# A change to a kernel

A Trainium2 kernel in raw Bass. Each change is traced through the code before it is run; then its result is given, and at the end why.

## The inputs

From the reference program:

~~~python
kernel_name = 'mk_seq_preln_d1_jaxref_r8_3629d3'
~~~

The reference program's inputs, by name, type and shape:

~~~text
L0_attn_x: float32 [8, 512, 128]
L0_attn_norm_w: float32 [128]
L0_attn_W_in: float32 [512, 128]
L0_attn_conv_w: float32 [256, 1, 4]
L0_attn_conv_b: float32 [256]
L0_attn_W_dt: float32 [256, 256]
L0_attn_b_dt: float32 [256]
L0_attn_W_B: float32 [16, 256]
L0_attn_W_C: float32 [16, 256]
L0_attn_A_log: float32 [256, 16]
L0_attn_D_param: float32 [256]
L0_attn_W_out: float32 [128, 256]
L0_attn_residual_scale: float32 []
L0_ffn_Wg: float32 [128, 16]
L0_ffn_w1: float32 [16, 128, 512]
L0_ffn_w2: float32 [16, 512, 128]
~~~

## The kernel

This version passes the check below. Parts that the changes do not touch are left out, as marked.

~~~python
from contextlib import ExitStack
import concourse.bass as bass
from concourse import mybir
ALU = mybir.AluOpType
ACT = mybir.ActivationFunctionType
AX_X = mybir.AxisListType.X
F32 = mybir.dt.float32
BF16 = mybir.dt.bfloat16
I32 = mybir.dt.int32
P = 128
SEG = 10
SLOT = SEG + 1
SPW = 6
HALF = 3
WIN = SPW * SEG
COLS = WIN + 1
TAPS = 4
GRID = WIN + TAPS
# ... lines 19 to 27 left out
def mamba_moe(nc, x, norm_w, W_in, conv_w, conv_b, W_dt, b_dt, W_B, W_C, A_log, D_param, W_out,
              residual_scale, Wg, w1, w2, out):
    B, T, DM = x.shape
    DI, NST = A_log.shape
    E, _, F = w1.shape
    H = DI // P
    RH = NST * B
    ROWS = H * RH
    NSEG = (T + SEG - 1) // SEG
# ... lines 37 to 39 left out
    NT = TOK // P
# ... lines 41 to 43 left out
    assert DM == P and TILES * P == 512 and CAP == 256 and NWIN == 9 and B * SEG * H == 160
    BS = B * SEG
# ... lines 46 to 48 left out
    SQC = H * NST + 1
    CP0 = 8
    CGRP = [(0, 6), (6, CP0)]
    NP = NST - CP0
    WHOLE = [0, 1, 2, 3, 4, 5, 6, 7, 15, 16, 17, 18, 19, 20, 30, 31]
    HALVES = [k for k in range(H * NST) if k not in WHOLE]
    PARTS = 3
    BROW = 2 * 32 + 1
    with ExitStack() as ctx:
# ... lines 58 to 63 left out
        b_d = dram("b_d", (NWIN, SPW, NST, BS))
# ... lines 65 to 67 left out
        b0_d = dram("b0_d", (NST, B))
# ... lines 69 to 83 left out
        asc = sb("asc", [P, H, NST])
# ... lines 85 to 101 left out
        z = sb("z", [P, H * NST * B * WIN])
        h = sb("h", [P, RING, ROWS * SLOT])
        scr = sb("scr", [P, RING * (NST + NP) * BS])
        bb = scr[:, 0:RING * NST * BS].rearrange("p (r c) -> p r c", r=RING)
        cc4 = scr[:, RING * NST * BS:].rearrange("p (r c) -> p r c", r=RING)
# ... lines 107 to 127 left out
        bsb = sb("bsb", [P, SPW, B, SEG])
        b0b = sb("b0b", [P, NST, B])
        cs = sb("cs", [NST, SPW * BS])
# ... lines 131 to 147 left out
            return ps[:, k, :]
        def bankc(k):
            return ps[:, k, 0:B * COLS]
        def upper_half(t):
            return t.bitcast(BF16).rearrange("p (c two) -> p c two", two=2)[:, :, 1]
        def region(G):
            if G % 2:
                return ps[:, 2, :]
            return ps[:, 0:2, :].rearrange("p k c -> p (k c)")
        sq_b = sqb[:].rearrange("p (b r) -> p b r", r=SQC)
        sq_r = sqb[:].rearrange("p (b r) -> p r b", r=SQC)
        zrow = z[:].rearrange("p (r b t) -> p r b t", r=H * NST, b=B)
        zall = z[:].rearrange("p (r t) -> p r t", t=WIN)
        nat = z[:, 0:18 * P].rearrange("p (k c) -> p k c", c=P)
        win_n = z[:, 18 * P:22 * P].rearrange("p (k c) -> p k c", c=P)
        ld_tap = sem("ld_tap"); ld_small = sem("ld_small"); ld_cb = sem("ld_cb"); ld_wd = sem("ld_wd"); ld_wo = sem("ld_wo")
        ld_bc = sem("ld_bc"); ld_x0 = sem("ld_x0"); ld_x1 = sem("ld_x1"); ld_x = sem("ld_x"); ld_xx = sem("ld_xx")
        ld_bb = [sem(f"ld_bb{r}") for r in range(RING)]; ld_b0 = sem("ld_b0")
        ld_cc = [sem(f"ld_cc{r}") for r in range(RING)]
        ld_cd = [sem(f"ld_cd{r}") for r in range(2)]; st_c0 = sem("st_c0"); ld_cq = sem("ld_cq"); st_cd = sem("st_cd")
        st_b = sem("st_b"); st_c = sem("st_c"); st_b0 = sem("st_b0"); st_xx = sem("st_xx")
        st_x1 = sem("st_x1"); st_lg = sem("st_lg")
        const_pool = sem("const_pool"); const_dve = sem("const_dve"); asc_s = sem("asc_s")
        taps_a = sem("taps_a"); taps_v = sem("taps_v"); wtr_done = sem("wtr_done"); nwh_s = sem("nwh_s")
        w_x0 = sem("w_x0"); w_x1 = sem("w_x1"); w_rest = sem("w_rest"); w_out = sem("w_out")
        ln_first = sem("ln_first")
        rs_s = sem("rs_s"); da_zero = sem("da_zero")
        ln_stat = sem("ln_stat"); ln_small = sem("ln_small"); xx_made = sem("xx_made"); xn_ready = sem("xn_ready")
        xT_done = sem("xT_done"); xnT_ready = sem("xnT_ready")
        xh_done = sem("xh_done"); th_done = sem("th_done"); cb_split = sem("cb_split"); g_done = sem("g_done"); tg_done = sem("tg_done")
        xc_ready = sem("xc_ready"); sg_made = sem("sg_made")
        dt_done = sem("dt_done"); bc_done = sem("bc_done"); dt_read = sem("dt_read");
        ln_step = sem("ln_step"); dt_step = sem("dt_step")
        cs_ready = sem("cs_ready"); cs_split = sem("cs_split"); bsb_ready = sem("bsb_ready"); b0_ready = sem("b0_ready")
        u_done = sem("u_done")
        tanh_done = sem("tanh_done")
        exp_done = sem("exp_done"); bm_done = sem("bm_done"); gscan = sem("gscan")
        sq_done = sem("sq_done"); nrm_done = sem("nrm_done")
        s8_ready = sem("s8_ready"); fac_done = sem("fac_done")
        rec_done = sem("rec_done")
        h0_ready = sem("h0_ready"); cb_done = sem("cb_done"); cm_done = sem("cm_done"); cp_done = sem("cp_done")
        y_done = sem("y_done"); yg_done = sem("yg_done"); pre_done = sem("pre_done")
        last_root = sem("last_root"); h2_last = sem("h2_last"); op_done = sem("op_done"); x1_done = sem("x1_done"); st2_done = sem("st2_done")
        rstd2_done = sem("rstd2_done"); h2_ready = sem("h2_ready"); h2T_done = sem("h2T_done")
        h2T_ready = sem("h2T_ready"); lg_done = sem("lg_done"); lg_ready = sem("lg_ready")
        stat_step = sem("stat_step"); stat2_step = sem("stat2_step")
        N_SMALL = 5
        LAST_SEGS = NSEG - SPW * (NWIN - 1)
        LS = NSEG - 1
        LAST_STEPS = T - SEG * LS
        assert LAST_STEPS == 2
        last_done = sem("last_done"); cp_last = sem("cp_last")
        def steps(S):
            return LAST_STEPS if S == LS else SEG
        def residual(o):
            return (xx, xnb) if o == NWIN - 1 else (xxr, h2b)
        def turned(o):
            return xnT_h2 if o == NWIN - 1 else h2T
        def logits(o):
            return lg_last if o == NWIN - 1 else lgb
        def lg_place(o):
            if o < NWIN - 2:
                return YB, LCOL
            return (PB, CBANK[0])[o - NWIN + 2], 0
        def place_of(S):
            return S // SPW, S % SPW
        xnT_h2 = xnT[:].rearrange("p b t -> p (b t)").rearrange("p (i m) -> p i m", m=P)
        lg_last = thx[:, 1, 0:TILES * E].rearrange("p (i e) -> p i e", e=E)
        rstd_last = lnp[:, 0, :]
        dAf = scr[:]
        hf_ = h[:].rearrange("p r c -> p (r c)")
        NS = E * CT
        def take(area, start, *shape):
            n = 1
            for d in shape:
                n *= d
            flat = area[:, start:start + n]
            names = "abcd"[:len(shape)]
            pat = " ".join(names)
            sizes = {c: d for c, d in zip(names, shape)}
# ... lines 228 to 233 stand in the diff
        w1s, o = take(z, o, WR, F)
        w2s, o = take(z, o, WR, FC, DM)
        ohlo, o = take(z, o, NT * P // 2)
        ohlo = ohlo.bitcast(BF16).rearrange("p (q l k) -> p q l k", l=P, k=LOK)
        iofull, o = take(z, o, LOK * P // 2)
        iofull = iofull.bitcast(BF16).rearrange("p (l k) -> p l k", k=LOK)
        iot, o = take(z, o, NT * NS // 2)
        iot = iot.bitcast(BF16).rearrange("p (c k) -> p c k", k=NT)
        hTs, o = take(hf_, 0, 2, FC, CAP)
        xTs, o = take(hf_, o, 2, CAP)
        ohhi, o = take(hf_, o, NT * NS // 2)
        ohhi = ohhi.bitcast(BF16).rearrange("p (c k) -> p c k", k=NT)
        idw, o = take(hf_, o, NT * NS)
        idw = idw.bitcast(BF16).rearrange("p (f c k) -> p f c k", f=2, c=NS)
        gtw, o = take(hf_, o, NT * NS * 3 // 2)
        gtw = gtw.bitcast(BF16).rearrange("p (f c k) -> p f c k", f=3, c=NS)
        o = 0
        lga, o = take(dAf, o, NT * E)
        em, o = take(dAf, o, NT * E)
        ex, o = take(dAf, o, NT * E)
        cand, o = take(dAf, o, NT * E)
        def half(o, n):
            t, o = take(dAf, o, n // 2)
            return t.bitcast(BF16), o
        ohe, o = half(o, NT * E)
        eq, o = half(o, NT * E)
        pick, o = half(o, NT * E)
        iomk, o = half(o, NT * E)
        iome, o = half(o, NT * E)
        cum, o = take(dAf, o, NT * E)
        keep, o = take(dAf, o, NT * E)
        mx, o = take(dAf, o, NT)
        im, o = half(o, NT)
        loc, o = take(dAf, o, NT)
        upper, o = take(dAf, o, NT)
        tile_no, o = half(o, NT)
        lo, o = half(o, NT)
        se, o = take(dAf, o, NT)
        gw, o = take(dAf, o, NT)
        part1, o = take(dAf, o, 1)
        place, o = half(o, NT)
        held, o = take(dAf, o, NS)
        gparts, o = take(dAf, o, 3 * NT // 2)
        gparts = gparts.bitcast(BF16).rearrange("p (f k) -> p f k", f=3)
        iol, o = take(dAf, o, P)
        empty, o = take(dAf, o, NS)
        gs, o = take(dAf, o, NS)
        tot = bst[:].rearrange("p i c -> p (i c)")[:, 0:E]
        totp = bst2[:].rearrange("p i c -> p (i c)")[:, 0:E]
        sidx = sb("sidx", [P, NS], I32)
        gidx = sb("gidx", [P, NS], I32)
        row0 = sb("row0", [P, 1], I32)
        PRE, SLOTS, GATES = 0, 6, 7
        ld_lg = sem("ld_lg")
        ld_w1 = [sem(f"ld_w1{k}") for k in range(WR)]
        ld_w2 = [sem(f"ld_w2{k}") for k in range(WR)]
        iol_ready = sem("iol_ready"); full_ready = sem("full_ready")
        gathered = [sem(f"gathered{k}") for k in range(E)]
        scattered = sem("scattered"); row0_ready = sem("row0_ready"); first_gather = sem("first_gather")
        rt = sem("rt"); em_ready = sem("em_ready"); ex_done = sem("ex_done")
        tot_ready = sem("tot_ready"); pre_mm = sem("pre_mm"); pre_read = sem("pre_read")
        hi_ready = sem("hi_ready"); lo_ready = sem("lo_ready"); places_in = sem("places_in"); parts_in = sem("parts_in")
        gtw_done = sem("gtw_done"); slots_done = sem("slots_done"); gates_done = sem("gates_done")
        gs_ready = sem("gs_ready"); idx_ready = sem("idx_ready")
        xeT_done = sem("xeT_done"); xeT_ready = sem("xeT_ready"); up_done = sem("up_done")
        relu_a = sem("relu_a"); relu_b = sem("relu_b"); down_done = sem("down_done")
        fin_made = sem("fin_made")
        def sp_tail(sp):
            sp.wait_ge(exp_done, NG * NSEG)
            def load_w1(e, k):
                sp.dma_start(w1s[:, k, :], w1[bass.ds(e, 1)].rearrange("o m f -> (o m) f")).then_inc(ld_w1[k], 16)
            def load_w2(e, k):
                sp.dma_start(w2s[:, k], w2[bass.ds(e, 1)].rearrange("o (c p) m -> (o p) c m", p=P)).then_inc(ld_w2[k], 16)
            for e in range(WR):
                load_w1(e, e)
                load_w2(e, e)
            for e in range(E - WR):
                sp.wait_ge(up_done, 2 * (e + 1))
                load_w1(e + WR, e % WR)
                sp.wait_ge(down_done, e + 1)
                load_w2(e + WR, e % WR)
            sp.wait_ge(scattered, 16 * NS)
        def pool_tail(pool):
            def gather(e):
                for t in range(CT):
                    i = CT * e + t
                    pool.indirect_dma_start(xs[:, e, t, :], None, rows_d,
                                            bass.IndirectOffsetOnAxis(ap=gidx[:, i:i + 1], axis=0),
                                            bounds_check=TOK - 1, oob_is_err=False).then_inc(gathered[e], 16)
            def scatter(e):
                for t in range(CT):
                    i = CT * e + t
                    pool.indirect_dma_start(outr, bass.IndirectOffsetOnAxis(ap=sidx[:, i:i + 1], axis=0),
                                            xs[:, e, t, DM:2 * DM], None,
                                            bounds_check=TOK - 1, oob_is_err=False).then_inc(scattered, 16)
            pool.wait_ge(exp_done, NG * NSEG)
            pool.wait_ge(row0_ready, 1)
            pool.wait_ge(h2_ready, NWIN - 1)
            pool.indirect_dma_start(xs[:, E - 1, CT - 1, :], None, rows_d[0:WIN * (NWIN - 2)],
                                    bass.IndirectOffsetOnAxis(ap=row0[:, 0:1], axis=0),
                                    bounds_check=WIN * (NWIN - 2) - 1, oob_is_err=False).then_inc(first_gather, 16)
            pool.wait_ge(first_gather, 16)
            pool.wait_ge(st_x1, 96 * NWIN)
            pool.wait_ge(idx_ready, 1)
# ... lines 338 to 348 stand in the diff
            act.wait_ge(em_ready, 1)
            act.activation(ex, em, ACT.Exp).then_inc(ex_done, 1)
            for m in range(2):
                k0, k1 = m * NT // 2, (m + 1) * NT // 2
                act.wait_ge(hi_ready, m + 1)
                act.activation(idw[:, 0, :, k0:k1], ohhi[:, :, k0:k1], ACT.Identity, scale=part1).then_inc(parts_in, 1)
            def turn_in(e, q):
                act.wait_ge(xeT_done, e + 1)
                at_least(act, up_done, 2 * (e - 1))
                act.copy(xTs[:, q, :], ps[:, q, 0:CAP]).then_inc(xeT_ready, 1)
            def relu(e, q):
                act.wait_ge(up_done, 2 * e + 1)
                at_least(act, down_done, e - 1)
                act.activation(hTs[:, q, 0:2].rearrange("p c s -> p (c s)"), ps[:, 2 + 2 * q, :],
                               ACT.Relu).then_inc(relu_a, 1)
            turn_in(0, 0)
            for e in range(1, E):
                turn_in(e, e % 2)
                relu(e - 1, (e - 1) % 2)
            relu(E - 1, (E - 1) % 2)
        def route_step(dve, n):
            def step(ins):
                n[0] += 1
                ins.then_inc(rt, 1)
                dve.wait_ge(rt, n[0])
            return step
        def route_consts(dve, n):
            step = route_step(dve, n)
            dve.tensor_copy(part1, sidx[:, 0:1])
            dve.memset(keep, 1.0)
            dve.tensor_copy(iol, iota_i[:]).then_inc(iol_ready, 1)
            dve.wait_ge(iol_ready, 1)
            step(dve.memset(keep.rearrange("p (e k) -> p e k", k=NT)[:, :, 0], 0.0))
            dve.tensor_scalar(iomk.rearrange("p (k e) -> p k e", e=E), iol[:, 0:E].unsqueeze(1).to_broadcast([P, NT, E]),
                              float(-E), None, ALU.add)
            dve.tensor_scalar(iome.rearrange("p (e k) -> p e k", k=NT), iol[:, 0:E].unsqueeze(2).to_broadcast([P, E, NT]),
                              float(-E), None, ALU.add)
            dve.tensor_copy(place, iol[:, 0:NT])
            step(dve.tensor_scalar(iot, iol[:, 0:NS].unsqueeze(2).to_broadcast([P, NS, NT]), float(-NS), None, ALU.add))
        def dve_tail(dve, n):
            v3 = lambda t: t.rearrange("p (k e) -> p k e", e=E)
            e3 = lambda t: t.rearrange("p (e k) -> p e k", k=NT)
            step = route_step(dve, n)
            dve.wait_ge(ld_lg, 16)
            step(dve.tensor_reduce(mx, v3(lga), AX_X, ALU.max))
            step(dve.tensor_tensor(v3(eq), v3(lga), mx.unsqueeze(2).to_broadcast([P, NT, E]), ALU.is_equal))
            step(dve.tensor_tensor(pick, eq, iomk, ALU.mult))
            step(dve.tensor_reduce(im, v3(pick), AX_X, ALU.min))
            step(dve.tensor_tensor(e3(ohe), e3(iome), im.unsqueeze(1).to_broadcast([P, E, NT]), ALU.is_equal))
            step(dve.tensor_tensor_scan(cum, keep, ohe, 0.0, ALU.mult, ALU.add))
            dve.tensor_copy(tot, e3(cum)[:, :, NT - 1]).then_inc(tot_ready, 1)
            dve.tensor_tensor(v3(em), v3(lga), mx.unsqueeze(2).to_broadcast([P, NT, E]), ALU.subtract).then_inc(em_ready, 1)
            dve.wait_ge(pre_mm, 1)
            dve.tensor_scalar(totp, ps[:, PRE, 0:E], -1.0, None, ALU.add).then_inc(pre_read, 1)
            dve.wait_ge(pre_read, 1)
            step(dve.tensor_tensor(e3(cand), e3(cum), totp.unsqueeze(2).to_broadcast([P, E, NT]), ALU.add))
            step(dve.tensor_tensor(cum, cand, ohe, ALU.mult))
            step(dve.tensor_reduce(loc, e3(cum).rearrange("p e k -> p k e"), AX_X, ALU.add))
            step(dve.tensor_scalar(upper, loc, float(P), None, ALU.is_ge))
            dve.scalar_tensor_tensor(out=tile_no, in0=im, scalar=float(CT), in1=upper, op0=ALU.mult, op1=ALU.add)
            step(dve.scalar_tensor_tensor(out=lo, in0=upper, scalar=float(-P), in1=loc, op0=ALU.mult, op1=ALU.add))
            dve.wait_ge(full_ready, 1)
            for m in range(2):
                k0, k1 = m * NT // 2, (m + 1) * NT // 2
                dve.tensor_tensor(ohhi[:, :, k0:k1], iot[:, :, k0:k1], tile_no[:, k0:k1].unsqueeze(1).to_broadcast([P, NS, NT // 2]),
                                  ALU.is_equal).then_inc(hi_ready, 1)
                dve.wait_ge(hi_ready, m + 1)
                dve.tensor_tensor(idw[:, 1, :, k0:k1], ohhi[:, :, k0:k1], place[:, k0:k1].unsqueeze(1).to_broadcast([P, NS, NT // 2]),
                                  ALU.mult).then_inc(places_in, 1)
                for q in range(k0 // LOK, k1 // LOK):
                    dve.tensor_tensor(ohlo[:, q], iofull, lo[:, q * LOK:(q + 1) * LOK].unsqueeze(1).to_broadcast([P, P, LOK]),
                                      ALU.is_equal).then_inc(lo_ready, 1)
            dve.wait_ge(slots_done, 1)
            step(dve.tensor_reduce(held, ps[:, SLOTS, 0:2 * NS].rearrange("p (f c) -> p c f", c=NS), AX_X, ALU.add))
            dve.tensor_scalar(gidx[:], held, float(-NT), 0.0, ALU.add, ALU.max).then_inc(idx_ready, 1)
            dve.wait_ge(ex_done, 1)
            step(dve.tensor_reduce(se, v3(ex), AX_X, ALU.add))
            step(dve.reciprocal(gw, se))
            for f in range(3):
                step(dve.tensor_copy(gparts[:, f, :], gw))
# ... lines 429 to 440 left out
            def take_out(e):
# ... lines 442 to 448 left out
                ins.then_inc(fin_made, 1)
# ... lines 450 to 460 left out
        def pe_tail(pe):
# ... lines 462 to 497 left out
            def down(e, k):
# ... lines 499 to 502 left out
                at_least(pe, fin_made, e - 1)
# ... lines 504 to 528 left out
        def _(sp):
# ... lines 530 to 540 left out
            sp.dma_start(z[0:NST, 14 * P:16 * P], W_C).then_inc(ld_bc, 16)
            sp.dma_start(z[32:32 + NST, 14 * P:16 * P], W_B).then_inc(ld_bc, 16)
            sp.dma_start(z[:, 16 * P:18 * P], W_out).then_inc(ld_wo, 16)
            sp.dma_start(wg_s[:], Wg).then_inc(ld_wo, 16)
            for q in range(2):
                sp.dma_start(xxr[q * GRID:(q + 1) * GRID, :, :], xq[q, WIN - 3:WIN - 3 + GRID]).then_inc(ld_x1, 16)
# ... lines 547 to 549 left out
            def store_b(v):
                sp.wait_ge(bsb_ready, v + 1)
                sp.dma_start(b_d[v].rearrange("s n c -> n s c"),
                             bsb[32:32 + NST].rearrange("p s b t -> p s (b t)")).then_inc(st_b, 16)
            def store_c(v):
# ... lines 555 to 557 left out
                sp.dma_start(c_d[v].rearrange("s n c -> n s c"),
                             cs[CP0:NST].rearrange("p (s c) -> p s c", c=BS)).then_inc(st_c, 16)
# ... lines 560 to 566 left out
            def spread_b(S):
# ... lines 568 to 570 left out
                sp.dma_start(bb[:, S % RING, :], b_d[w, s].rearrange("(o n) c -> o (n c)", o=1)
                             .to_broadcast([P, NST * BS])).then_inc(ld_bb[S % RING], 16)
# ... lines 573 to 584 left out
            def load_x(v):
                sp.wait_ge(xx_made, 1 if v == 2 else v)
                sp.wait_ge(xn_ready, 1 if v == 2 else v)
                t0 = WIN * v - 3
# ... lines 589 to 595 left out
            def store_out(o, n):
# ... lines 597 to 601 left out
                for buf, dst, width, c0 in ((nrm2, rows_d, 2 * DM, 0), (res, rows_d, 2 * DM, DM), (res, outr, DM, 0)):
                    for q in range(2):
                        d = dst[bass.ds(WIN * o + q * T, (TILES - 1) * 2 * T + n), c0:c0 + DM]
# ... lines 605 to 607 left out
            def store_lg(o, n):
                sp.wait_ge(lg_ready, o + 1)
                for q in range(2):
                    d = lg_d[bass.ds(WIN * o + q * T, (TILES - 1) * 2 * T + n), :]
# ... lines 612 to 617 left out
            sp.dma_start(b0_d, b0s[32:32 + NST, :]).then_inc(st_b0, 16)
            store_b(0)
            sp.wait_ge(st_b0, 16)
            sp.dma_start(b0b[:].rearrange("p n b -> p (n b)"),
                         b0_d.rearrange("(o n) b -> o (n b)", o=1).to_broadcast([P, NST * B])).then_inc(ld_b0, 16)
# ... lines 623 to 630 left out
            for S in range(NSEG):
# ... lines 632 to 641 left out
                if s == 0 and w >= 2:
                    store_lg(w - 2, WIN)
# ... lines 644 to 652 left out
                if s == (3 if w == NWIN - 1 else 4) and w >= 1:
                    store_out(w - 1, WIN)
            store_lg(NWIN - 2, WIN)
            store_lg(NWIN - 1, T - WIN * (NWIN - 1))
            sp.wait_ge(st_lg, 32 * NWIN)
            sp.dma_start(lga, lg_d.rearrange("(p k) e -> p (k e)", p=P)).then_inc(ld_lg, 16)
            store_out(NWIN - 1, T - WIN * (NWIN - 1))
# ... lines 660 to 662 left out
        def _(pool):
# ... lines 664 to 708 left out
            def products(S, halves=range(H)):
# ... lines 710 to 715 left out
                for hf in halves:
                    us = cols(u[:, w % 2], hf)[:, :, SEG * s + 1:SEG * s + 1 + SEG]
                    pool.tensor_tensor(
                        hr[:, hf * RH:(hf + 1) * RH, 1:SLOT].rearrange("p (n b) t -> p n b t", b=B),
                        us.unsqueeze(1).to_broadcast([P, NST, B, SEG]),
                        bb[:, S % RING, :].rearrange("p (n b t) -> p n b t", b=B, t=SEG),
                        ALU.mult).then_inc(bm_done, 1)
            def c_last(S):
# ... lines 724 to 728 left out
                m = rows(h, S % RING).rearrange("p (f r) t -> p f r t", f=H)[:, :, CP0 * B:NST * B, 0:n]
                pool.tensor_tensor(m, m, cc4[:, S % RING, :].rearrange("p (r t) -> p r t", t=SEG)[:, :, 0:n]
# ... lines 731 to 809 left out
        def _(act):
# ... lines 811 to 833 left out
            def decay(G):
# ... lines 835 to 837 left out
                if s % HALF == 0:
                    act.wait_ge(tanh_done, max(tanh_at[w, k, s // HALF] for k in range(r0 // B, (r1 - 1) // B + 1)))
                at_least(act, gscan, G - 1)
                n = LAST_STEPS - 1 if S == LS else SEG
                act.activation(region(G)[:, 0:(r1 - r0) * SLOT].rearrange("p (r c) -> p r c", c=SLOT)[:, :, 1:1 + n],
                               zall[:, r0:r1, SEG * s:SEG * s + n], ACT.Exp, scale=16.0).then_inc(exp_done, 1)
            def square_last(S, part):
# ... lines 845 to 848 left out
                act.activation(sq_r[:, r0 // B:r1 // B, :],
                               rows(h, S % RING)[:, r0:r1, SEG].rearrange("p (r b) -> p r b", b=B),
# ... lines 851 to 856 left out
                                         bias=lnp[:, 3, i:i + 1])
                ins.then_inc(xn_ready, 1)
            def add_norm(v):
                at_least(act, st_xx, 16 * v)
                for i in range(TILES):
                    ins = act.activation(xx[:, i, :], xt[:, i, :], ACT.Identity, scale=lnp[:, 4, i:i + 1],
                                         bias=lnp[:, 2, i:i + 1])
                ins.then_inc(xx_made, 1)
            def silu_x(v, hf):
                at_least(act, xc_ready, 2 * (v - 1) + hf + 1)
                act.wait_ge(xh_done, 2 * v + hf + 1)
                act.activation(thx[:, hf, :], bankc((PA, PB)[hf]), ACT.Tanh).then_inc(th_done, 1)
            def tanh_gate(v, hf):
                act.wait_ge(g_done, hf + 1 if v == 0 else 2 * (v + 1))
                if hf == 0:
                    at_least(act, yg_done, SPW * (v - 1))
                act.activation(sgn[:, v % 2, hf, :], bankc((PA, PB)[hf]), ACT.Tanh).then_inc(tg_done, 1)
            def half_tanh_dt(v, hf):
                at_least(act, u_done, H * (v - 1))
                act.wait_ge(dt_done, 2 * v + hf + 1)
                act.activation(dtb[:, v % 2, hf, :], bankc((PA, PB)[hf]), ACT.Tanh, scale=0.5,
                               bias=bdt[:, hf:hf + 1]).then_inc(dt_read, 1)
            def evac_bc(v):
                act.wait_ge(bc_done, v + 1)
                at_least(act, st_c, 16 * v)
                at_least(act, st_c0, 16 * v)
                grp = lambda t: t.rearrange("p (b c) -> p b c", b=B)
                act.copy(cs[:].rearrange("p (s b t) -> p b s t", s=SPW, b=B),
                         grp(ps[0:NST, PB, 0:B * COLS])[:, :, 0:WIN]
                         .rearrange("p b (s t) -> p b s t", t=SEG)).then_inc(cs_ready, 1)
                at_least(act, st_b, 16 * v)
                act.copy(bsb[32:32 + NST].rearrange("p s b t -> p b s t"),
                         grp(ps[32:32 + NST, PB, 0:B * COLS])[:, :, 1:COLS]
                         .rearrange("p b (s t) -> p b s t", t=SEG)).then_inc(bsb_ready, 1)
            def log_dt(v):
                act.wait_ge(dt_read, 2 * (v + 1))
                act.activation(dtb[:, v % 2], dtb[:, v % 2], ACT.Ln, scale=-0.5, bias=sgb[:, 0:1]).then_inc(ln_step, 1)
            def clamp_dt(v):
                act.wait_ge(ln_step, v + 1)
                act.activation(dtb[:, v % 2], dtb[:, v % 2], ACT.Tanh, scale=-0.5 / 0.0495,
                               bias=spb[:, 0:1]).then_inc(dt_step, 1)
            def scale_dt(v):
                act.wait_ge(dt_step, 2 * v + 1)
                act.activation(dtb[:, v % 2], dtb[:, v % 2], ACT.Copy, scale=0.0495 / 0.5, bias=0.0505).then_inc(dt_step, 1)
            def make_h2(o):
                act.wait_ge(rstd2_done, 4 * (o + 1))
                res, nrm2 = residual(o)
                at_least(act, st_x1, 96 * o)
                at_least(act, h2T_done, o)
                for i in range(TILES):
                    ins = act.activation(nrm2[:, i, :], res[:, i, :], ACT.Identity, scale=rstd2[:, i:i + 1],
                                         bias=nbias2[:, i:i + 1])
                ins.then_inc(h2_ready, 1)
            def evac_h2T(o):
                act.wait_ge(h2T_done, o + 1)
                if o < NWIN - 1:
                    at_least(act, lg_done, o)
                act.copy(turned(o)[:].rearrange("p i m -> p (i m)"), bank(PB if o < NWIN - 1 else CBANK[1])).then_inc(h2T_ready, 1)
            tanh_at = {}
            def part_of(k):
                return next(g for g, (r0, r1) in enumerate(GRAN) if (k + 1) * B <= r1)
            def row_tanh(v, k, t0, t1):
                if v >= NWIN:
                    return
                if v == NWIN - 1:
                    t1 = min(t1, T - WIN * v - 1)
                at_least(act, dt_step, 2 * (v + 1))
                if v > 0:
                    S_last = SPW * (v - 1) + (HALF if t1 <= HALF * SEG else SPW) - 1
                    act.wait_ge(exp_done, NG * S_last + part_of(k) + 1)
                hf, n = k // NST, k % NST
                act.activation(zrow[:, k, :, t0:t1],
                               dtb[:, v % 2, hf, :].rearrange("p (b c) -> p b c", b=B)[:, :, 1 + t0:1 + t1],
                               ACT.Tanh, scale=asc[:, hf, n:n + 1]).then_inc(tanh_done, 1)
                for half in range(2):
                    if t0 < (half + 1) * HALF * SEG and t1 > half * HALF * SEG:
                        tanh_at[v, k, half] = len(tanh_at_ops) + 1
                tanh_at_ops.append(k)
            tanh_at_ops = []
            def first_half(v, k0, k1):
# ... lines 937 to 943 stand in the diff
                    row_tanh(v, k, 0, WIN)
            def opening_rows(k0, k1, t1):
                for k in range(k0, k1):
                    row_tanh(0, k, 0, t1)
            act.wait_ge(nwh_s, 1)
            act.wait_ge(wtr_done, 2)
            act.activation(wT[:, 4:8, :].rearrange("p k c -> p (k c)"), bank(1), ACT.Identity,
                           scale=nwh[:, 0:1]).then_inc(w_x1, 1)
            act.wait_ge(wtr_done, 3)
            act.activation(wT[:, 8:10, :].rearrange("p k c -> p (k c)"), ps[:, 2, 0:2 * P], ACT.Identity, scale=nwh[:, 0:1])
            act.copy(wT[:, 10:12, :].rearrange("p k c -> p (k c)"), ps[:, 2, 2 * P:4 * P])
            evac_xT(0)
            act.wait_ge(wtr_done, 4)
            act.copy(wT[:, 12:16, :].rearrange("p k c -> p (k c)"), bank(3)).then_inc(w_rest, 1)
            act.wait_ge(wtr_done, 5)
            act.copy(wT[:, 16:18, :].rearrange("p k c -> p (k c)"), ps[:, 4, 0:2 * P]).then_inc(w_out, 1)
            for hf in range(H):
                silu_x(0, hf)
            for hf in range(H):
                half_tanh_dt(0, hf)
            log_dt(0)
            clamp_dt(0)
            tanh_gate(0, 0)
# ... lines 967 to 973 stand in the diff
            for S in range(NSEG):
                w, s = place_of(S)
                v1, v2, o = w + 1, w + 2, w - 1
                prep, ln, out_ = v1 < NWIN, v2 < NWIN, o >= 0
                if S == 0:
                    opening_rows(16, 27, WIN)
                decay(NG * S + 2)
                if S == 0:
                    opening_rows(27, 32, WIN)
                elif s == 3:
                    first_half(v1, 0, 3)
                decay(NG * S + 3)
                if s == 0 and w > 0:
                    if prep:
                        silu_x(v1, 1)
                    second_half(w, 0, 2)
                elif s == 1 and prep:
                    half_tanh_dt(v1, 0)
                    half_tanh_dt(v1, 1)
                elif s == 2 and prep:
                    evac_bc(v1)
                    clamp_dt(v1)
                elif s == 3:
                    if prep:
                        tanh_gate(v1, 0)
                        tanh_gate(v1, 1)
                    if w == NWIN - 1:
                        make_h2(o)
                elif s == 4 and out_:
                    make_h2(o)
                elif s == 5:
                    whole(v1, 5, 7)
                if S + 1 < NSEG:
                    square_last(S, 0)
                if S == 0:
                    silu_x(1, 0)
                elif s == 0:
                    second_half(w, 2, 3)
                elif s == 1:
                    second_half(w, 14, 15)
                elif s == 3:
                    first_half(v1, 3, 5)
                elif s == 4:
                    first_half(v1, 15, 16)
                elif s == 5:
                    whole(v1, 7, 8)
                if S + 1 < NSEG:
                    square_last(S, 1)
                if S == 0:
                    silu_x(1, 1)
                if s == 5:
                    whole(v1, 8, 9)
                if s == 3 and ln:
                    evac_xT(v2)
                if s == (3 if w == NWIN - 1 else 4) and out_:
                    evac_h2T(o)
                if S + 1 < NSEG:
                    decay(NG * S + 4)
                    decay(NG * S + 5)
                if s == 0:
                    second_half(w, 0 if w == 0 else 3, 14)
                elif s == 1:
                    if prep:
                        log_dt(v1)
                    second_half(w, 15, 16)
                elif s == 2:
                    if prep:
                        scale_dt(v1)
                    if ln:
                        norm_x(v2)
                        add_norm(v2)
                elif s == 3:
                    first_half(v1, 5, 15)
                elif s == 4:
                    if ln:
                        silu_x(v2, 0)
                    whole(v1, 0, 5)
                elif s == 5:
                    whole(v1, 9, 16)
            evac_h2T(NWIN - 1)
            act_tail(act)
        @block.vector
        def _(dve):
# ... lines 1057 to 1068 left out
            dve.memset(sq_b[:, :, H * NST], 1e-8 ** 2 / P)
# ... lines 1070 to 1109 left out
            def evac_bc():
# ... lines 1111 to 1113 left out
                dve.tensor_copy(b0s[32:32 + NST, :], grp(ps[32:32 + NST, bk, 0:B * COLS])[:, :, 0]).then_inc(b0_ready, 1)
                dve.tensor_copy(bsb[32:32 + NST].rearrange("p s b t -> p b s t"),
                                grp(ps[32:32 + NST, bk, 0:B * COLS])[:, :, 1:COLS]
                                .rearrange("p b (s t) -> p b s t", t=SEG)).then_inc(bsb_ready, 1)
                dve.tensor_copy(cs[:].rearrange("p (s b t) -> p b s t", s=SPW, b=B),
                                grp(ps[0:NST, bk, 0:B * COLS])[:, :, 0:WIN]
                                .rearrange("p b (s t) -> p b s t", t=SEG)).then_inc(cs_ready, 1)
# ... lines 1121 to 1136 left out
            def restart(k, last):
                dve.wait_ge(fac_done, k + 1)
                at_least(dve, y_done, k - RING + 1)
                dve.scalar_tensor_tensor(
                    out=rows(h, k % RING)[:, :, 0].rearrange("p (r b) -> p r b", b=B),
                    in0=ps[:, YB, FCOL:FCOL + B].unsqueeze(1).to_broadcast([P, H * NST, B]), scalar=1.0,
                    in1=last.rearrange("p (r b) -> p r b", b=B), op0=ALU.min, op1=ALU.mult).then_inc(h0_ready, 1)
            def gate_y(S):
# ... lines 1145 to 1149 left out
                dve.tensor_tensor(
                    yg[:, w % 2].rearrange("p h b t -> p (h b) t")[:, :, 3 + SEG * s:3 + SEG * (s + 1)],
                    ps[:, YB, 0:H * BS].rearrange("p (r t) -> p r t", t=SEG),
                    sgn[:, w % 2].rearrange("p h (b c) -> p (h b) c", c=COLS)[:, :, SEG * s:SEG * (s + 1)],
# ... lines 1154 to 1177 left out
            def last_y():
# ... lines 1179 to 1182 left out
                xl = xc[:, w % 3].rearrange("p f (b c) -> p f b c", c=COLS)[:, :, :, SEG * s:SEG * s + n]
                sl = sgn[:, w % 2].rearrange("p f (b c) -> p f b c", c=COLS)[:, :, :, SEG * s:SEG * s + n]
# ... lines 1185 to 1196 left out
                for hf in range(H):
                    ins = dve.tensor_tensor(yg[:, w % 2, hf, :, 3 + SEG * s:3 + SEG * s + n], yl[:, hf], sl[:, hf], ALU.mult)
                ins.then_inc(yg_done, 1)
            def c_mult(S, j, n0, n1):
# ... lines 1201 to 1207 left out
                dve.tensor_tensor(m, m, ps[:, bk, c0:c0 + (n1 - n0) * BS].rearrange("p (r t) -> p r t", t=SEG)[:, :, 0:n]
# ... lines 1209 to 1276 left out
            for hf in range(H):
                dve.tensor_tensor(rows(h, 2)[:, hf * RH:(hf + 1) * RH, 1].rearrange("p (n b) -> p n b", b=B),
                                  u0[:, hf * B:(hf + 1) * B].unsqueeze(1).to_broadcast([P, NST, B]),
# ... lines 1280 to 1282 left out
            dve.tensor_tensor(sq_r[:, 0:H * NST, :], h_first.rearrange("p (r b) -> p r b", b=B),
# ... lines 1284 to 1288 left out
            for S in range(NSEG):
# ... lines 1290 to 1331 left out
                restart(S + 1, rows(h, S % RING)[:, :, SEG])
# ... lines 1333 to 1344 left out
        def _(pe):
# ... lines 1346 to 1388 left out
            def project_x(v, hf, k0=0, k1=TAPS):
                if k0 == 0:
# ... lines 1391 to 1397 left out
                if k0 == 0:
# ... lines 1399 to 1402 left out
                for k in range(k0, k1):
                    ins = pe.matmul(bankc((PA, PB)[hf]), wT[:, hf * TAPS + k, :], xnT[:, :, k:k + COLS],
                                    start=False, stop=(k == TAPS - 1))
                if k1 == TAPS:
# ... lines 1407 to 1501 left out
            def sum_states(S, n0, n1):
                hr = rows(h, S % RING).rearrange("p (f r) t -> p f r t", f=H)
                for n in range(n0, n1):
                    pe.matmul(ps[:, YB, 0:H * BS], ident[:], hr[:, :, n * B:(n + 1) * B, 0:SEG],
                              start=(n == 0), stop=False)
            def sum_y(S):
# ... lines 1508 to 1513 left out
                sum_states(S, CP0, NST)
                for hf in range(H):
                    ins = pe.matmul(ps[:, YB, hf * BS:(hf + 1) * BS], diag_d[:, hf, :],
                                    xc[:, w % 3, hf, :].rearrange("p (b c) -> p b c", c=COLS)[:, :, SEG * s:SEG * (s + 1)],
# ... lines 1518 to 1549 left out
            for S in range(NSEG):
# ... lines 1551 to 1588 left out
                idling = SPW * (NWIN - 2) + HALF <= S < NSEG - 2
                if idling:
                    if w == NWIN - 2 and s == HALF:
# ... lines 1592 to 1653 left out
~~~

## The check

Each version is built for the chip and then run in the instruction-level simulator with its race detector on. The run must end, and the outputs must be finite and agree with the reference within bounds. A version can fail by a data race, a semaphore race, a deadlock, NaN or inf, wrong values, a read of memory that it has not written, or a refusal by the build. The simulator fills memory that was never written with NaN and refuses most reads of bytes that still belong to an earlier tile. The race detector takes semaphore waits and drains, with what follows from them, as order. Queue order serves between TensorE's matmuls and transposes, except in the row-tile case below; on another engine it does not order a compute instruction's write after an earlier compute instruction's read, whatever the distance. It also counts as data races, when nothing orders them, two engines on one PSUM bank and 32-partition quadrant, reads included; two matmuls from different row tiles of one tiling mode into one bank and quadrant; and two Pool instructions in which different Q7 cores both read or both write the same 16 partitions, the cores being counted from each operand's start partition. A wait on an engine's compute instruction covers its earlier compute instructions. Most reads of SBUF or PSUM bytes last written under another tensor's name are refused, padding included.

## Change 1, to the kernel above

~~~diff
--- before.py
+++ after.py
@@ -228,6 +228,7 @@
             return (flat if len(shape) == 1 else flat.rearrange(f"p ({pat}) -> p {pat}", **sizes)), start + n
         WR = 4
         AHEAD = 8
+        FIRST = 4
         LOK = 8
         o = 0
         xs, o = take(z, o, E, CT, 2 * DM)
@@ -338,11 +339,14 @@
             for e in range(AHEAD):
                 gather(e)
             pool.wait_ge(idx_ready, 2)
-            for e in range(E):
+            for e in range(AHEAD - 2):
                 pool.wait_ge(fin_made, e + 1)
                 scatter(e)
-                if e + AHEAD < E:
-                    gather(e + AHEAD)
+            for e in range(AHEAD, E):
+                gather(e)
+            for e in range(AHEAD - 2, E):
+                pool.wait_ge(fin_made, e + 1)
+                scatter(e)
         def act_tail(act):
             act.wait_ge(iol_ready, 1)
             act.copy(iofull, iol.unsqueeze(2).to_broadcast([P, P, LOK])).then_inc(full_ready, 1)
@@ -937,7 +941,7 @@
                 for k in HALVES[k0:k1]:
                     row_tanh(v, k, 0, HALF * SEG)
             def second_half(v, k0, k1):
-                for k in (list(range(NST)) if v == 0 else HALVES)[k0:k1]:
+                for k in (range(max(k0, FIRST), k1) if v == 0 else HALVES[k0:k1]):
                     row_tanh(v, k, HALF * SEG, WIN)
             def whole(v, k0, k1):
                 for k in WHOLE[k0:k1]:
@@ -967,7 +971,8 @@
             tanh_gate(0, 1)
             act.wait_ge(dt_step, 2)
             act.wait_ge(da_zero, 1)
-            opening_rows(0, 11, HALF * SEG)
+            opening_rows(0, FIRST, WIN)
+            opening_rows(FIRST, 11, HALF * SEG)
             decay(0)
             opening_rows(11, 16, HALF * SEG)
             decay(1)
~~~

### Trace

1. The hunks in order.
 - Hunk 1 adds the Python constant `FIRST = 4`.
 - Hunk 2 alters `pool_tail`. Scatters 0 to 5 run first, then gathers 8 to E-1, then scatters 6 to E-1. It touches `xs` (in `z`), `rows_d`, `outr`, `gidx`, `sidx`, `fin_made`, `gathered` and `scattered`.
 - Hunk 3 alters `second_half` for v = 0, which becomes `range(max(k0, FIRST), k1)`. It touches `z`, `dtb`, `tanh_done` and the dictionary `tanh_at`.
 - Hunk 4 alters the opening: rows 0 to 3 get one tanh over all of `WIN`, and rows 4 to 10 get `HALF * SEG` as before.

2. Sizes. `B * SEG * H == 160` with SEG = 10 and H = DI // P; the W_in tiles and `WHOLE` reaching row 31 suggest H = 2, NST = 16 and B = 8. Then `z` has 32·8·60 = 15360 floats per partition. With E = 16, CT = 2, F = 512, FC = 4 and NT = 32, the tail's areas are xs 8192, w1s 2048, w2s 2048, ohlo 2048, iofull 512 and iot 512. They sum to 15360, exactly `z`, which supports these values. No allocation changes.

3. Hunk 1: does `FIRST` shadow a name in use? The printed code shows no other `FIRST`. The assignment stands in the function body that encloses the engine blocks, before they are traced, so closures see it.

4. Hunk 2, the counts. The first loop scatters e = 0..5, the gather loop takes e = 8..15, and the last loop scatters e = 6..15. Gathers 0..7 come from `for e in range(AHEAD)`. Every e is gathered once and scattered once, with two DMAs each. `sp.wait_ge(scattered, 16 * NS)` needs 16·32 = 512, and 16 experts × 2 × 16 = 512 arrive. Each `gathered[e]` still reaches 32.

5. Hunk 2, slots. Could gather 8 have relied on scatter 0 having freed something? `take(z, o, E, CT, 2 * DM)` gives each expert its own place, so gather 8 writes floats 4096 to 4607 and scatter 0 reads 128-float halves inside 0 to 511. No slot is reused. The earlier tenant of those bytes is the `zrow` data, last read by decays, and `pool.wait_ge(exp_done, NG * NSEG)` stands above. The probing gather into `xs[:, E - 1, CT - 1, :]` is followed by `pool.wait_ge(first_gather, 16)`, so gather 15 comes after it. Gathers read `rows_d` and scatters write `outr`, which are different tensors. `gidx` is covered by `idx_ready` 1, and `sidx` by the wait for 2 that still precedes every scatter.

6. Hunk 2, deadlock. Pool now holds gathers 8 to 15 until `fin_made` reaches 6, while gathers 0 to 7 have been issued. Does finishing expert 5 need expert 8's rows? On ScalarE the order is turn_in(6), relu(5), turn_in(7), relu(6), turn_in(8). relu(5) needs `up_done` 11, and turn_in(6) before it needs xeT 6 and `up_done` 10. So ScalarE's part for expert 5 needs inputs only up to expert 6. The TensorE order stands in omitted lines. The buffers limit its lead: `xTs` has two places, and turn_in(8) waits for up of expert 6. A lead of one expert, or of two, needs at most expert 7, which is issued. A lead of three before down(5) would be needed to close a cycle, and nothing printed suggests that with two transpose banks `ps[:, q, ...]`.
 The middle trip: once fin_made is 6, gathers 8 to 15 are issued with no wait between them, after which scatter 6 waits for fin_made 7. The last trip waits for 16. Expert 8 onwards is then available without any scatter. VectorE's take_out writes into its own expert's `xs`, so it does not wait on a scatter for space. No cycle is visible.

7. Hunk 3, which rows the calls now cover at v = 0. At S = 0 the branch `if s == 0 and w > 0` is false, so `second_half(w, 0, 2)` is skipped. The chain `if S == 0: silu_x(1, 0)` skips `second_half(w, 2, 3)`. Then `second_half(w, 0 if w == 0 else 3, 14)` gives range(4, 14). At s = 1, `(14, 15)` gives row 14 and `(15, 16)` gives row 15. So rows 4 to 15 get columns 30 to 59. Rows 0 to 3 get 0 to 59 from `opening_rows(0, FIRST, WIN)`, and rows 16 to 31 get `WIN` in the two other openings. No column is missed and none is doubled. For v > 0 the expression is still `HALVES[k0:k1]`.

8. The dictionary. For a row with t0 = 0 and t1 = 60, `row_tanh` enters both halves: 0 < 30 and 60 > 0, then 0 < 60 and 60 > 30. With t1 = 30, the second test 30 > 30 is false, so rows 4 to 15 enter half 1 only in their later call. `decay` at s = 3 of window 0 needs `tanh_at[0, k, 1]` for every k. Its first use is `decay(NG * S + 4)` with S = 2, after s = 0 and s = 1 have been traced. No key is missing.

9. The counts of `tanh_done`. Four activations fewer are issued in window 0 (rows 0 to 3, 8 calls become 4). Would a wait for a later value then hang? The printed wait is `max(tanh_at[w, k, s // HALF] ...)`, and its entries come from `len(tanh_at_ops) + 1`, so they shrink with it. First trip: rows 0 to 3 take counts 1 to 4, rows 4 to 10 take 5 to 11, and decay(0) waits for at most 11, all issued before it. Decay(1) waits for 16, after rows 11 to 15. No printed literal wait on this semaphore exists.

10. Hunk 4, the aliasing. `nat = z[:, 0:18 * P]` holds weights for the TensorE transposes. Rows 0 to 3 span floats 0 to 1919, thus nat tiles 0 to 14. The newly early bytes are columns 30 to 59 of each 60-float group. Could a transpose still be reading them? ScalarE has passed `act.wait_ge(wtr_done, 5)`, the wait before the last evacuation, wT 16:18. The five groups evacuated hold 4+4+4+4+2 = 18 tiles. The loads and tap writes of those tiles precede the transposes. `win_n` starts at 2304, beyond row 3, so FIRST = 4 keeps away from it. Half-row writes at 30-float spacing already touched the same tiles.

11. The source of the longer tanh. It reads `dtb[:, 0, hf, ...]` at columns 1 to 60 of COLS = 61, in bounds. Those are made by scale_dt(0), which adds the second `dt_step`. `act.wait_ge(dt_step, 2)` stands before the opening, and `row_tanh` asks for 2 again. scale_dt(0) itself is not in the printed part, but the wait for 2 is.

12. Overwriting `dtb[:, 0]` comes at half_tanh_dt(2), in window 1. Window 0's decays at s = 3 wait for the half-1 tanh counts, which cover all earlier tanh instructions, so those reads are ordered before that write. Overwriting row 0 to 3 of `z` in window 1 keeps its wait `exp_done >= NG * S_last + part + 1`, with S_last = 5 for whole rows. The operands are SBUF fp32 on ScalarE with a [P, 1] scale, as in every other row.

13. Weighing. Values are unchanged, every semaphore total is met, and no new pair of accesses lacks an order. The riskiest new access is the early write of columns 30 to 59 of rows 0 to 3 over nat, closed by `act.wait_ge(wtr_done, 5)`. The remaining doubt is the hidden TensorE lead in the tail, for which `AHEAD - 2` leaves two experts in hand. The forecast is a pass.

Verdict before the run: it passes the check (chance of passing: 93 in 100).

### Result

The version passed the check. It also gave the right result on a Trainium2 chip.

## Why change 1 passed

A near version deadlocked:

~~~text
DeadlockException: Deadlock detected!
simulate(): machine quiescent with 5 timeline(s) still parked — deadlock:
  Core 0: PE waits for PL, PL waits for DVE, DVE waits for PE.
  Core 0: PE is stuck at I-9770 (EventSemaphore, just before kernel.py:487): gathered8 (Sem215) is 0 and must be >= 32. PL I-2056 (DMACopy, kernel.py:321) would add 16, but comes 9 instructions after I-2042, where PL is stuck; 1 more instruction would add to it.
[cut]
~~~

From that version to this one:

~~~diff
--- before.py
+++ after.py
@@ -340,10 +340,10 @@
                 gather(e)
             pool.wait_ge(idx_ready, 2)
-            for e in range(AHEAD):
+            for e in range(AHEAD - 2):
                 pool.wait_ge(fin_made, e + 1)
                 scatter(e)
             for e in range(AHEAD, E):
                 gather(e)
-            for e in range(AHEAD, E):
+            for e in range(AHEAD - 2, E):
                 pool.wait_ge(fin_made, e + 1)
                 scatter(e)
~~~

The risky place is the new gap in `pool_tail`. Pool issues experts 0 to 7 in advance, and gathers 8 to 15 now stand behind a run of waits `pool.wait_ge(fin_made, e + 1)`. The line that keeps this right is `for e in range(AHEAD - 2):`. Its last wait is for `fin_made` 6.

Finishing an expert needs the next expert's rows. In `act_tail`, `turn_in(e, e % 2)` precedes `relu(e - 1, (e - 1) % 2)`, and `turn_in` waits for `xeT_done`. By that order expert 5 needs gather 6, and by TensorE's order gather 7; both are already issued, so gather 8 is reached.

The near version had `range(AHEAD)`, so its last wait was for `fin_made` 8. Expert 7's `relu` stands behind `turn_in(8)`, which needs gather 8, and gather 8 stood behind that wait. The message shows the circle: PE waits for `gathered8` at 0, Pool is stuck at I-2042 ahead of I-2056, and VectorE waits for PE. It does not name the value Pool waited for. The rule, from the code: no wait ahead of a gather may depend on that gather. Whether `AHEAD - 1` would do was not run.

For rows 0 to 3 of `z`, `act.wait_ge(wtr_done, 5)` covers the early tanh writes over `nat`, and `tanh_at` recounts itself.

The trace in hindsight. Step 6 decided it: by the ScalarE order expert 5 needs rows up to expert 6, a lead of two needs at most expert 7, and gathers 0 to 7 are issued.

Step 6 is false in "needs xeT 6": `turn_in(6)` waits for `xeT_done` 7. Step 10 is false in "30-float spacing": the half-row writes start 60 floats apart and are 30 wide.

Step 6 guessed at the left-out TensorE order and `take_out`; step 9 rested on the left-out row groups. Step 11 is false in "made by scale_dt(0)": with the diff, ScalarE's code from `clamp_dt(0)` to `act.wait_ge(dt_step, 2)` is printed whole and makes no such call, so the second `dt_step` must come from another engine, in lines left out. The pass settles the doubt on the TensorE lead for `AHEAD - 2`. Step 13 ranked the `nat` writes as riskiest, with the TensorE lead as the remaining doubt; the near run shows the lead was the tighter one.

To carry over. When gathers are moved behind waits for finished work on an in-order queue, find for the last such wait which gathers its work needs, counting the consumers' look-ahead, and check that all of them are issued earlier.
